# A change to a kernel

A Trainium2 kernel in Tile for eight cores. Each change is traced through the code before it is run; then its result is given, and at the end why.

## The inputs

From the reference program:

~~~python
kernel_name = 'mk_macaron_d1_jaxref_r8_b293f8'
~~~

The reference program's inputs, by name, type and shape, before any split over the cores:

~~~text
L0_attn_x: bfloat16 [2, 2048, 128]
L0_attn_rope_cos: bfloat16 [508, 4]
L0_attn_rope_sin: bfloat16 [508, 4]
L0_attn_wq: bfloat16 [128, 128]
L0_attn_wk: bfloat16 [128, 128]
L0_attn_wv: bfloat16 [128, 128]
L0_attn_wo: bfloat16 [128, 128]
L0_attn_q_norm_w: bfloat16 [8]
L0_attn_k_norm_w: bfloat16 [8]
L0_ffn_gate_w: bfloat16 [8, 128]
L0_ffn_w_gate: bfloat16 [8, 128, 176]
L0_ffn_w_up: bfloat16 [8, 128, 176]
L0_ffn_w_down: bfloat16 [8, 176, 128]
L0_ffn_sw_gate: bfloat16 [128, 176]
L0_ffn_sw_up: bfloat16 [128, 176]
L0_ffn_sw_down: bfloat16 [176, 128]
L0_ffn_shared_gate_w: bfloat16 [1, 128]
~~~

## The kernel

This version passes the check below.

~~~python
import math
import numpy as np
import ml_dtypes
import concourse.tile as tile
import concourse.bass as bass
from concourse import mybir
A = mybir.ActivationFunctionType
O = mybir.AluOpType
AX = mybir.AxisListType
BF = mybir.dt.bfloat16
F16 = mybir.dt.float16
F32 = mybir.dt.float32
I32 = mybir.dt.int32
GROUPS = [list(range(8))]
NCH = 13
SHIFT = 50.0
BG = 1.8
def input_shard_spec():
    return {}
def _selector():
    s = np.zeros((9, NCH * 128), np.float32)
    for i in range(1584):
        s[i // 176, i] = 1.0
    return s.astype(ml_dtypes.bfloat16)
def _rope_pad():
    t = np.zeros((64, 8), np.float32)
    t[:, 0:4] = 1.0
    return t.astype(ml_dtypes.bfloat16)
class Kern:
    def __init__(self, tc, ins, outs, cp, wp, pp):
        self.tc, self.nc, self.ins, self.out = tc, tc.nc, ins, outs[0]
        self.cp, self.wp, self.pp = cp, wp, pp
    def ps(self, tag, shape, dt, name):
        return self.pp.tile(shape, dt, name=name, tag=tag, bufs=3 if tag == "S" else 1)
    def identity(self):
        nc, cp = self.nc, self.cp
        ones = self.ones = cp.tile([128, 128], F32, name="ones")
        nc.gpsimd.memset(ones[:], 1.0)
        self.mhalf = cp.tile([128, 64], F32, name="mhalf")
        nc.gpsimd.memset(self.mhalf[:], -0.5)
        warm = cp.tile([128, 1], F32, name="warm")
        nc.scalar.activation(warm[:], ones[:, 0:1], A.Silu)
        self.id32 = cp.tile([128, 128], F32, name="id32")
        nc.gpsimd.affine_select(out=self.id32[:], in_=ones[:], compare_op=O.is_equal, fill=0.0, base=0,
                                pattern=[[-1, 128]], channel_multiplier=1)
        self.id16 = cp.tile([128, 128], F16, name="id16")
        nc.gpsimd.tensor_copy(self.id16[:], self.id32[:])
        self.idb = cp.tile([128, 128], BF, name="idb")
        nc.gpsimd.tensor_copy(self.idb[:], self.id32[:])
    def consts(self):
        nc, cp, ins = self.nc, self.cp, self.ins
        with self.tc.high_priority():
            self.identity()
        self.x0 = []
        warm = self.pewarm = cp.tile([128, 512], BF, name="pe_warm")
        nc.vector.memset(warm[:], 0.0)
        pw = self.ps("S", [128, 2, 512], F32, "pe_warm_out")
        for _ in range(16):
            nc.tensor.matmul(pw[:, 0, :], warm[:, 0:128], warm[:], start=True, stop=True)
        pids, pida = nc.sync.partition_id(), nc.scalar.partition_id()
        x = ins["L0_attn_x"]
        self.wg = cp.tile([128, NCH * 128], BF, name="wg")
        self.wu = cp.tile([128, NCH * 128], BF, name="wu")
        gw = self.gw = cp.tile([9, 128], BF, name="gw")
        nc.gpsimd.dma_start(out=gw[0:8, :], in_=ins["L0_ffn_gate_w"][:, :])
        nc.gpsimd.dma_start(out=gw[8:9, :], in_=ins["L0_ffn_shared_gate_w"][:, :])
        for h in range(2):
            xb = cp.tile([128, 2, 128], BF, name=f"xb{h}")
            ends = x[h].rearrange("(s q) c -> s q c", q=512)[0::3]
            nc.sync.dma_start(out=xb[:, 0, :], in_=ends[:, bass.ds(pids * 64, 64), :])
            e, pid = (nc.sync, pids) if h else (nc.scalar, pida)
            e.dma_start(out=xb[:, 1, :], in_=x[h, bass.ds(pid * 128 + 512, 128), :])
            self.x0.append(xb)
            if not h:
                for e0 in (0, 4):
                    for eng, w, n in ((nc.scalar, self.wg, "L0_ffn_w_gate"), (nc.sync, self.wu, "L0_ffn_w_up")):
                        eng.dma_start(out=w[:, 176 * e0:176 * e0 + 704].rearrange("p (e i) -> p e i", e=4), in_=ins[n][e0:e0 + 4].rearrange("e h i -> h e i"))
                nc.scalar.dma_start(out=self.wg[:, 1408:1584], in_=ins["L0_ffn_sw_gate"][:, :])
                nc.sync.dma_start(out=self.wu[:, 1408:1584], in_=ins["L0_ffn_sw_up"][:, :])
        self.sel = cp.tile([128, NCH * 128], BF, name="sel")
        nc.vector.memset(self.sel[:], 0.0)
        selt = self.nc.inline_tensor(_selector(), name="selt")
        nc.gpsimd.dma_start(out=self.sel[0:9, :], in_=selt[:, :])
        self.wd = cp.tile([128, NCH, 128], BF, name="wd")
        nc.sync.dma_start(out=self.wd[:, 0:11, :], in_=ins["L0_ffn_w_down"].rearrange("e i h -> (e i) h").rearrange("(c p) h -> p c h", p=128))
        nc.sync.dma_start(out=self.wd[:, 11, :], in_=ins["L0_ffn_sw_down"][0:128, :])
        nc.sync.dma_start(out=self.wd[0:48, 12, :], in_=ins["L0_ffn_sw_down"][128:176, :])
        wraw = self.wraw = cp.tile([128, 4, 128], BF, name="wraw")
        for i, n in enumerate(("wq", "wk", "wv", "wo")):
            nc.sync.dma_start(out=wraw[:, i, :], in_=ins["L0_attn_" + n][:, :])
        nw = cp.tile([128, 2, 8], BF, name="nw")
        for i, n in enumerate(("q_norm_w", "k_norm_w")):
            nc.gpsimd.dma_start(out=nw[:, i, :], in_=ins["L0_attn_" + n][:].unsqueeze(0).broadcast_to([128, 8]))
        dram = self.nc.dram_tensor("rope_tab", [512, 8], BF)
        padt = self.nc.inline_tensor(_rope_pad(), name="rope_pad")
        nc.gpsimd.dma_start(out=dram[0:4, :], in_=padt[0:4, :])
        nc.gpsimd.dma_start(out=dram[4:512, 0:4], in_=ins["L0_attn_rope_cos"][:, :])
        nc.gpsimd.dma_start(out=dram[4:512, 4:8], in_=ins["L0_attn_rope_sin"][:, :])
        pidg = nc.gpsimd.partition_id()
        rb = cp.tile([128, 8], BF, name="rb")
        nc.gpsimd.dma_start(out=rb[0:64, :], in_=padt[:, :])
        nc.gpsimd.dma_start(out=rb[64:128, :], in_=dram[bass.ds(pidg * 64, 64), :])
        self.cos = cp.tile([128, 8], F32, name="cos")
        self.sin = cp.tile([128, 8], F32, name="sin")
        c4 = self.cos[:].rearrange("p (d two) -> p d two", two=2)
        s4 = self.sin[:].rearrange("p (d two) -> p d two", two=2)
        for i in range(2):
            nc.gpsimd.tensor_copy(c4[:, :, i], rb[:, 0:4])
        nc.gpsimd.tensor_scalar(s4[:, :, 0], rb[:, 4:8], -1.0, None, op0=O.mult)
        nc.gpsimd.tensor_copy(s4[:, :, 1], rb[:, 4:8])
        self.wqk = cp.tile([128, 2, 16, 8], F32, name="wqk")
        nc.gpsimd.tensor_scalar(self.wqk[:, 0], nw[:, 0:1, :].broadcast_to([128, 16, 8]), 1.0 / math.sqrt(8.0), None, op0=O.mult)
        nc.gpsimd.tensor_copy(self.wqk[:, 1], nw[:, 1:2, :].broadcast_to([128, 16, 8]))
        self.wcos = cp.tile([128, 2, 16, 8], F32, name="wcos")
        self.wsin = cp.tile([128, 2, 16, 8], F32, name="wsin")
        for a in range(2):
            nc.gpsimd.tensor_tensor(self.wcos[:, a], self.wqk[:, a], self.cos[:].unsqueeze(1).broadcast_to([128, 16, 8]), op=O.mult)
            for i in range(2):
                nc.gpsimd.tensor_tensor(self.wsin[:, a, :, i::2], self.wqk[:, a, :, 1 - i::2], self.sin[:, i::2].unsqueeze(1).broadcast_to([128, 16, 4]), op=O.mult)
        self.qtok, self.ktok, self.vown, self.kall, self.vall, self.kown = [], [], [], [], [], []
        for h in range(2):
            q = cp.tile([128, 2, 4, 4, 32], F16, name=f"qtok{h}")
            k = cp.tile([128, 2, 2, 4, 32], F16, name=f"ktok{h}")
            v = cp.tile([128, 2, 16, 9], F16, name=f"vown{h}")
            nc.gpsimd.memset(q[:], 0.0)
            nc.gpsimd.memset(k[:], 0.0)
            nc.gpsimd.memset(k[:, :, :, :, 16], 1.0)
            nc.gpsimd.memset(v[:, :, :, 8], 1.0)
            self.qtok.append(q)
            self.ktok.append(k)
            self.vown.append(v)
            self.kown.append([cp.tile([128, 256], F16, name=f"kown{h}{t}") for t in range(2)])
            self.kall.append([cp.tile([128, 8, 256], F16, name=f"kall{h}{t}") for t in range(2)])
            self.vall.append(cp.tile([128, 8, 2 * 16 * 9], F16, name=f"vall{h}"))
        self.cTs = [cp.tile([128, 256], F16, name=f"cT{i}") for i in range(2)]
        self.qz = [cp.tile([128, 4, 4, 64], F16, name=f"qz{i}") for i in range(2)]
        for z in self.cTs:
            nc.vector.memset(z[:], 0.0)
        for z in self.qz:
            nc.gpsimd.memset(z[:], 0.0)
        self.nc_ = 0
        self.hold = self.tail = False
        self.gwT = None
    def prep_gate(self):
        nc, cp, gw = self.nc, self.cp, self.gw
        pt = self.ps("pv", [128, 9], BF, "pt_gw")
        nc.tensor.transpose(pt[:], gw[:], self.idb[0:9, 0:9])
        self.gwT = cp.tile([128, 9], BF, name="gwT")
        nc.vector.tensor_copy(self.gwT[:, 0:8], pt[:, 0:8])
        nc.vector.tensor_scalar(self.gwT[:, 8:9], pt[:, 8:9], 0.5, None, op0=O.mult)
    def prep_weights(self):
        nc, cp, wraw = self.nc, self.cp, self.wraw
        pw = self.ps("pv", [128, 4, 128], BF, "pt_w")
        for i in range(4):
            nc.tensor.transpose(pw[:, i, :], wraw[:, i, :], self.idb[:])
        self.wqkvo = cp.tile([128, 512], BF, name="wqkvo")
        nc.vector.tensor_copy(self.wqkvo[:], pw[:].rearrange("p a b -> p (a b)"))
    def rsqrt(self, x, scale, eps, n, pre, power=False, pool=True, fill=()):
        nc, wp = self.nc, self.wp
        v = wp.tile([128, n], F32, name=pre + "_rv", tag=f"rs_v{n}", bufs=2)
        nc.vector.tensor_scalar(v[:], x, scale, eps, op0=O.mult, op1=O.add)
        y = wp.tile([128, n], F32, name=pre + "_rs", tag=f"rs_y{n}", bufs=2)
        if power:
            nc.gpsimd.tensor_tensor(y[:], v[:], self.mhalf[:, 0:n], op=O.pow)
            return y
        sh = wp.tile([128, n], I32, name=pre + "_sh", tag=f"rs_sh{n}", bufs=2)
        nc.vector.tensor_scalar(sh[:], v[:].bitcast(I32), 1, None, op0=O.logical_shift_right)
        nc.vector.tensor_scalar(y[:].bitcast(I32), sh[:], -1.0, float(0x5F3759DF), op0=O.mult, op1=O.add)
        t = wp.tile([128, n], F32, name=pre + "_t", tag=f"rs_t{n}", bufs=2)
        if n > 2 and pool:
            g = nc.gpsimd
            for _ in range(2):
                g.tensor_tensor(t[:], y[:], y[:], op=O.mult)
                g.tensor_tensor(t[:], t[:], v[:], op=O.mult)
                g.tensor_scalar(t[:], t[:], -0.5, 1.5, op0=O.mult, op1=O.add)
                g.tensor_tensor(y[:], y[:], t[:], op=O.mult)
            return y
        fill = iter(fill)
        for _ in range(2):
            nc.vector.tensor_tensor(t[:], y[:], y[:], op=O.mult)
            next(fill, int)()
            nc.vector.scalar_tensor_tensor(t[:], v[:], -0.5, t[:], op0=O.mult, op1=O.mult)
            next(fill, int)()
            nc.vector.scalar_tensor_tensor(y[:], t[:], 1.5, y[:], op0=O.add, op1=O.mult)
            next(fill, int)()
        return y
    def ln_steps(self, x, pre, split, res):
        nc, wp = self.nc, self.wp
        g = nc.gpsimd
        st = wp.tile([128, 2, 6], F32, name=pre + "_st", tag="ln_st", bufs=2)
        mv = wp.tile([128, 2, 2], F32, name=pre + "_mv", tag="ln_mv", bufs=2)
        for j in range(2):
            nc.vector.bn_stats(st[:, j, :], x[:, j, :])
        yield 0.3
        for j in range(2):
            nc.vector.bn_aggr(mv[:, j, :], st[:, j, :])
        rs = self.rsqrt(mv[:, :, 1], 1.0, 1e-5, 2, pre, True)
        yield 0.3, 0.8
        hi = wp.tile([128, 2, 128], F16, name=pre + "_hi", tag="ln_hi", bufs=2)
        if not split:
            for j in range(2):
                nc.vector.tensor_scalar(hi[:, j, :], x[:, j, :], mv[:, j, 0:1], rs[:, j:j + 1], op0=O.subtract, op1=O.mult)
            res.append((hi, None))
            yield 0.4, 0.4
            return
        xn = wp.tile([128, 2, 128], F32, name=pre + "_xn", tag="ln_xn", bufs=2)
        for j in range(2):
            nc.vector.tensor_scalar(xn[:, j, :], x[:, j, :], mv[:, j, 0:1], rs[:, j:j + 1], op0=O.subtract, op1=O.mult)
        yield 0.4
        nc.vector.tensor_copy(hi[:], xn[:])
        lo = wp.tile([128, 2, 128], F16, name=pre + "_lo", tag="ln_lo", bufs=2)
        g.tensor_tensor(lo[:], xn[:], hi[:], op=O.subtract)
        res.append((hi, lo))
        yield 0.3, 0.8
    def gating(self, lg, pre, bg, tag="m"):
        nc, wp = self.nc, self.wp
        e = nc.gpsimd if bg else nc.vector
        t8 = wp.tile([128, 2, 8], F32, name=pre + "_t8", tag="f_t8", bufs=2)
        for j in range(2):
            nc.vector.max(t8[:, j, :], lg[:, j, 0:8])
        yield 0.2
        nb = wp.tile([128, 2], F32, name=pre + "_nb", tag="f_nb", bufs=2)
        e.tensor_tensor(nb[:], t8[:, :, 0], t8[:, :, 1], op=O.add)
        e.tensor_scalar(nb[:], nb[:], -0.5, None, op0=O.mult)
        e.memset(t8[:, :, 2:8], 3.0e38)
        yield 0.3, 0.8
        rp = wp.tile([128, 2, 8], F32, name=pre + "_rp", tag="f_rp", bufs=2)
        for j in range(2):
            nc.vector.match_replace(rp[:, j, :], t8[:, j, :], lg[:, j, 0:8], -3.0e38)
        mk = wp.tile([128, 2, 9], F32, name=pre + "_mk", tag="f_mk", bufs=2)
        e.memset(mk[:], 1.0)
        nc.vector.tensor_tensor(mk[:, :, 0:8], rp[:], lg[:, :, 0:8], op=O.not_equal)
        th = wp.tile([128, 2, 9], F32, name=pre + "_th", tag="f_th", bufs=2)
        for j in range(2):
            nc.scalar.activation(th[:, j, 0:8], lg[:, j, 0:8], A.Tanh, bias=nb[:, j:j + 1], scale=1.0)
        nc.scalar.activation(th[:, :, 8], lg[:, :, 8], A.Tanh)
        yield 0.4, 1.0
        c = wp.tile([128, 2, 9], F16, name=pre + "_c", tag="f_c", bufs=2)
        nc.vector.scalar_tensor_tensor(c[:], th[:], 1.0, mk[:], op0=O.add, op1=O.mult)
        yield 0.2, 0.4
        pc = self.ps(tag, [9, 256], F16, pre + "_pc")
        for j in range(2):
            nc.tensor.transpose(pc[:, j * 128:(j + 1) * 128], c[:, j, :], self.id16[:])
        self.cT = self.cTs[self.nc_ % 2]
        self.nc_ += 1
        nc.vector.tensor_copy(self.cT[0:9, :], pc[:])
        yield 0.6
    def spread(self, cT, pre):
        nc = self.nc
        d = nc.dram_tensor(pre + "_cd", [9, 256], F16)
        nc.sync.dma_start(out=d[:, :], in_=cT[0:9, :])
        cb = self.cp.tile([128, NCH, 256], F16, name=pre + "_cb")
        for e in range(9):
            a, end = 176 * e, 176 * e + 176
            while a < end:
                n = min(end, (a // 128 + 1) * 128) - a
                nc.sync.dma_start(out=cb[a % 128:a % 128 + n, a // 128, :], in_=d[e:e + 1, :].broadcast_to([n, 256]))
                a += n
        return cb
    def ffn_bg(self, x, y, pre):
        bg = True
        nc, wp = self.nc, self.wp
        res = []
        yield from self.ln_steps(x, pre, True, res)
        hi, lo = res[0]
        pt = self.ps("m", [128, 4, 128], F16, pre + "_pt")
        for j in range(2):
            nc.tensor.transpose(pt[:, j, :], hi[:, j, :], self.id16[:])
        xT = wp.tile([128, 4, 128], F16, name=pre + "_xT", tag="f_xT", bufs=2)
        for j in range(2):
            nc.tensor.transpose(pt[:, 2 + j, :], lo[:, j, :], self.id16[:])
        nc.vector.tensor_copy(xT[:], pt[:])
        xhT = xT[:, 0:2, :].rearrange("p a b -> p (a b)")
        yield 0.6, 0.3
        pl = self.ps("m", [128, 2, 16], F32, pre + "_pl")
        for j in range(2):
            nc.tensor.matmul(pl[:, j, 0:9], xT[:, j, :], self.gwT[:], start=True, stop=False)
            nc.tensor.matmul(pl[:, j, 0:9], xT[:, 2 + j, :], self.gwT[:], start=False, stop=True)
        lg = wp.tile([128, 2, 9], F32, name=pre + "_lg", tag="f_lg", bufs=2)
        nc.vector.tensor_copy(lg[:], pl[:, :, 0:9])
        yield 0.6, 0.2
        yield from self.gating(lg, pre, bg)
        cT = self.cT
        hh = wp.tile([128, NCH, 256], F16, name=pre + "_h", tag="f_h", bufs=2)
        cb = self.spread(cT, pre)
        for c0 in range(0, NCH, 2):
            n = min(2, NCH - c0)
            rows = 128 if n == 2 else 48
            def mm(w, rhs, name):
                if self.tail:
                    p = self.ps("S", [128, 2, 512], F32, f"{pre}_{name}{c0}")[:, 0, :]
                    for i in range(n):
                        cc = c0 + i
                        nc.tensor.matmul(p[0:rows, i * 256:(i + 1) * 256], w[:, cc * 128:cc * 128 + rows], rhs, start=True, stop=True)
                    return p[0:rows, 0:n * 256]
                p = self.ps("m", [128, 512], F32, f"{pre}_{name}{c0}")
                self.cols += 512
                for i in range(n):
                    cc = c0 + i
                    nc.tensor.matmul(p[0:rows, i * 256:(i + 1) * 256], w[:, cc * 128:cc * 128 + rows], rhs, start=True, stop=True)
                return p[0:rows, 0:n * 256]
            def tl(name):
                return wp.tile([128, 512], F16, name=f"{pre}_{name}{c0}", tag="f_" + name, bufs=2)[0:rows, 0:n * 256]
            hv = hh[0:rows, c0:c0 + n, :].rearrange("p a b -> p (a b)")
            sg = tl("sgb")
            G = mm(self.wg, xhT, "g")
            if self.tail:
                nc.scalar.activation(sg, G, A.Silu)
                yield 0
                U = mm(self.wu, xhT, "u")
                nc.vector.tensor_tensor(hv, U, sg, op=O.mult)
                yield 0
                continue
            th = tl("th")
            def act(th=th, sg=sg, G=G):
                nc.scalar.activation(th, G, A.Tanh, scale=0.5)
                nc.vector.scalar_tensor_tensor(sg, th, 1.0, G, op0=O.add, op1=O.mult)
            self.deferred.append(act)
            yield 9.0, 1.0
            U = mm(self.wu, xhT, "u")
            nc.vector.scalar_tensor_tensor(hv, U, 0.5, sg, op0=O.mult, op1=O.mult)
            yield 9.0
        for c0 in range(0, NCH, 4):
            m = min(4, NCH - c0)
            rows = 128 if m == 4 else 48
            hv = hh[0:rows, c0:c0 + m, :]
            nc.vector.tensor_tensor(hv, hv, cb[0:rows, c0:c0 + m, :], op=O.mult)
            yield 0.3
        po = self.ps("pv" if self.tail else "m", [128, 2, 128], F32, pre + "_po")
        self.hold = True
        for j in range(2):
            for cc in range(NCH):
                rows = 128 if cc < 12 else 48
                nc.tensor.matmul(po[:, j, :], hh[0:rows, cc, j * 128:(j + 1) * 128], self.wd[0:rows, cc, :], start=(cc == 0), stop=(cc == NCH - 1))
                self.cols += 128
                if cc in (4, 8, 12) and (cc, j) != (12, 1):
                    yield 0.9
        nc.vector.scalar_tensor_tensor(y, po[:], 0.25, x[:], op0=O.mult, op1=O.add)
        self.hold = False
        yield 0.4
    def ffn_fg(self, x, y, pre, power=True, late=False, tail=False):
        nc, wp, V = self.nc, self.wp, self.nc.vector
        st = wp.tile([128, 2, 6], F32, name=pre + "_st", tag="ln_st", bufs=2)
        mv = wp.tile([128, 2, 2], F32, name=pre + "_mv", tag="ln_mv", bufs=2)
        for j in range(2):
            V.bn_stats(st[:, j, :], x[:, j, :])
        for j in range(2):
            V.bn_aggr(mv[:, j, :], st[:, j, :])
        rs = self.rsqrt(mv[:, :, 1], 1.0, 1e-5, 2, pre, power)
        yield
        if self.gwT is None:
            self.prep_gate()
        hi = wp.tile([128, 2, 128], F16, name=pre + "_hi", tag="ln_hi", bufs=2)
        for j in range(2):
            V.tensor_scalar(hi[:, j, :], x[:, j, :], mv[:, j, 0:1], rs[:, j:j + 1], op0=O.subtract, op1=O.mult)
        yield
        pt = self.ps("S" if late else "m", [128, 4, 128], F16, pre + "_pt")
        xT = wp.tile([128, 4, 128], F16, name=pre + "_xT", tag="f_xT", bufs=2)
        for j in range(2):
            nc.tensor.transpose(pt[:, j, :], hi[:, j, :], self.id16[:])
        V.tensor_copy(xT[:, 0:2], pt[:, 0:2])
        xhT = xT[:, 0:2, :].rearrange("p a b -> p (a b)")
        hh = wp.tile([128, NCH, 256], F16, name=pre + "_h", tag="f_h", bufs=2)
        G, S, C, U = {}, {}, {}, {}
        pool = range(7) if late else (2, 4) if tail else ()
        copied = range(7) if late else (1, 2, 3, 4)
        def span(p):
            n = 2 if p < 6 else 1
            return 2 * p, n, 128 if n == 2 else 48
        def issue(p):
            c0, n, rows = span(p)
            gu = G[p] = self.ps("S", [128, 2, 512], F32, f"{pre}_gu{p}")
            for a, w in ((0, self.wg), (1, self.wu)):
                for i in range(n):
                    cc = c0 + i
                    nc.tensor.matmul(gu[0:rows, a, i * 256:(i + 1) * 256], w[:, cc * 128:cc * 128 + rows], xhT, start=True, stop=True)
            S[p] = wp.tile([128, 512], F16, name=f"{pre}_sg{p}", tag="f_sgl" if late else "f_sg", bufs=7)
            nc.scalar.activation(S[p][0:rows, 0:n * 256], gu[0:rows, 0, 0:n * 256], A.Silu)
            U[p] = gu[0:rows, 1, 0:n * 256]
            if p in copied:
                U[p] = wp.tile([128, 512], F16, name=f"{pre}_su{p}", tag="f_su", bufs=7)[0:rows, 0:n * 256]
                nc.scalar.copy(U[p], gu[0:rows, 1, 0:n * 256])
        def mult(p):
            c0, n, rows = span(p)
            hv = hh[0:rows, c0:c0 + n, :].rearrange("p a b -> p (a b)")
            e = nc.gpsimd if p in pool else V
            e.tensor_tensor(hv, U[p], S[p][0:rows, 0:n * 256], op=O.mult)
        def spread(c0, copy=True):
            m = min(4, NCH - c0)
            rows = 128 if m == 4 else 48
            CB = self.ps("S", [128, 2, 512], F32, f"{pre}_cb{c0}")
            cv = CB[:].rearrange("p a b -> p (a b)")
            for i in range(m):
                cc = c0 + i
                nc.tensor.matmul(cv[0:rows, i * 256:(i + 1) * 256], self.sel[:, cc * 128:cc * 128 + rows], self.cT[:], start=True, stop=True)
            C[c0] = cv[0:rows, 0:m * 256]
            if copy:
                cs = wp.tile([128, 4, 256], F16, name=f"{pre}_cs{c0}", tag="f_cs", bufs=2)
                C[c0] = cs[0:rows, 0:m].rearrange("p a b -> p (a b)")
                nc.scalar.copy(C[c0], cv[0:rows, 0:m * 256])
        def weigh(c0):
            m = min(4, NCH - c0)
            rows = 128 if m == 4 else 48
            hv = hh[0:rows, c0:c0 + m, :].rearrange("p a b -> p (a b)")
            V.tensor_tensor(hv, hv, C[c0], op=O.mult)
        def down(c0):
            for j in range(2):
                for cc in range(c0, min(c0 + 4, NCH)):
                    rows = 128 if cc < 12 else 48
                    nc.tensor.matmul(po[j][:, 0:128], hh[0:rows, cc, j * 128:(j + 1) * 128], self.wd[0:rows, cc, :], start=(cc == 0), stop=(cc == 11))
        def low():
            xn = wp.tile([128, 2, 128], F32, name=pre + "_xn", tag="ln_xn", bufs=2)
            for j in range(2):
                V.tensor_scalar(xn[:, j, :], x[:, j, :], mv[:, j, 0:1], rs[:, j:j + 1], op0=O.subtract, op1=O.mult)
            lo = wp.tile([128, 2, 128], F16, name=pre + "_lo", tag="ln_lo", bufs=2)
            V.tensor_tensor(lo[:], xn[:], hi[:], op=O.subtract)
            return lo
        def rest():
            lo = low()
            yield
            pt = self.ps("m", [128, 4, 128], F16, pre + "_pt2")
            for j in range(2):
                nc.tensor.transpose(pt[:, 2 + j, :], lo[:, j, :], self.id16[:])
            V.tensor_copy(xT[:, 2:4], pt[:, 2:4])
            yield 0.6, 0.3
            pl = self.ps("m", [128, 2, 16], F32, pre + "_pl")
            for j in range(2):
                nc.tensor.matmul(pl[:, j, 0:9], xT[:, j, :], self.gwT[:], start=True, stop=False)
                nc.tensor.matmul(pl[:, j, 0:9], xT[:, 2 + j, :], self.gwT[:], start=False, stop=True)
            lg = wp.tile([128, 2, 9], F32, name=pre + "_lg", tag="f_lg", bufs=2)
            V.tensor_copy(lg[:], pl[:, :, 0:9])
            yield 0.6, 0.2
            yield from self.gating(lg, pre, True)
            C["cb"] = self.spread(self.cT, pre)
            yield 0.1, 8.0
        def rest2():
            cb = C["cb"]
            for c0 in range(0, NCH, 4):
                m = min(4, NCH - c0)
                rows = 128 if m == 4 else 48
                hv = hh[0:rows, c0:c0 + m, :]
                V.tensor_tensor(hv, hv, cb[0:rows, c0:c0 + m, :], op=O.mult)
                yield 0.2
            po = self.ps("m", [128, 2, 128], F32, pre + "_po")
            self.hold = True
            for j in range(2):
                for cc in range(NCH):
                    rows = 128 if cc < 12 else 48
                    nc.tensor.matmul(po[:, j, :], hh[0:rows, cc, j * 128:(j + 1) * 128], self.wd[0:rows, cc, :], start=(cc == 0), stop=(cc == NCH - 1))
                    self.cols += 128
                    if cc in (4, 8, 12) and (cc, j) != (12, 1):
                        yield 0.9
            V.scalar_tensor_tensor(y[:], po[:], 0.25, x[:], op0=O.mult, op1=O.add)
            self.hold = False
            yield 0.4, 0.3
        yield
        if late:
            self.rest, self.rest2 = rest, rest2
            for p in range(7):
                issue(p)
                mult(p)
                yield
            return
        pw = self.ps("pv", [128, 512], F32, pre + "_warm")
        def warm(n):
            for _ in range(n):
                nc.tensor.matmul(pw[:, 0:256], self.pewarm[:, 0:128], self.pewarm[:, 0:256], start=True, stop=True)
        issue(0)
        issue(1)
        lo = low()
        for j in range(2):
            nc.tensor.transpose(pt[:, 2 + j, :], lo[:, j, :], self.id16[:])
        issue(2)
        V.tensor_copy(xT[:, 2:4], pt[:, 2:4])
        mult(0)
        pl = self.ps("m", [128, 2, 16], F32, pre + "_pl")
        for j in range(2):
            nc.tensor.matmul(pl[:, j, 0:9], xT[:, j, :], self.gwT[:], start=True, stop=False)
            nc.tensor.matmul(pl[:, j, 0:9], xT[:, 2 + j, :], self.gwT[:], start=False, stop=True)
        lg = wp.tile([128, 2, 9], F32, name=pre + "_lg", tag="f_lg", bufs=2)
        warm(3)
        issue(3)
        V.tensor_copy(lg[:], pl[:, :, 0:9])
        yield
        g = self.gating(lg, pre, False)
        next(g)
        next(g)
        next(g)
        mult(1)
        warm(3)
        issue(4)
        mult(2)
        warm(3)
        issue(5)
        yield
        next(g)
        mult(3)
        run(g)
        warm(3)
        issue(6)
        mult(4)
        warm(3)
        po = [self.ps(t, [128, 512], F32, f"{pre}_po{t}") for t in ("m", "pv")]
        spread(0, False)
        mult(5)
        spread(4)
        mult(6)
        yield
        spread(8)
        weigh(0)
        down(0)
        spread(12, False)
        weigh(4)
        weigh(12)
        down(4)
        down(12)
        yield
        weigh(8)
        down(8)
        for j in range(2):
            V.scalar_tensor_tensor(y[:, j], po[j][:, 0:128], 0.25, x[:, j, :], op0=O.mult, op1=O.add)
        yield
    def qkv(self, x, h, bg):
        nc, wp, e = self.nc, self.wp, self.nc.vector
        pre = f"a{h}"
        if bg:
            res = []
            yield from self.ln_steps(x, pre, False, res)
            hi = res[0][0]
        else:
            st = wp.tile([128, 2, 6], F32, name=pre + "_st", tag="ln_st", bufs=2)
            mv = wp.tile([128, 2, 2], F32, name=pre + "_mv", tag="ln_mv", bufs=2)
            for j in range(2):
                e.bn_stats(st[:, j, :], x[:, j, :])
            for j in range(2):
                e.bn_aggr(mv[:, j, :], st[:, j, :])
            rs = self.rsqrt(mv[:, :, 1], 1.0, 1e-5, 2, pre, True)
            yield
            hi = wp.tile([128, 2, 128], F16, name=pre + "_hi", tag="ln_hi", bufs=2)
            for j in range(2):
                e.tensor_scalar(hi[:, j, :], x[:, j, :], mv[:, j, 0:1], rs[:, j:j + 1], op0=O.subtract, op1=O.mult)
        pt = self.ps("m", [128, 2, 128], F16, pre + "_pt")
        for j in range(2):
            nc.tensor.transpose(pt[:, j, :], hi[:, j, :], self.id16[:])
        xT = wp.tile([128, 2, 128], F16, name=pre + "_xT", tag="a_xT", bufs=2)
        nc.vector.tensor_copy(xT[:], pt[:])
        yield 0.6, 0.3
        raw = wp.tile([128, 2, 384], F32, name=pre + "_raw", tag="a_raw", bufs=1)
        sq = wp.tile([128, 2, 256], F32, name=pre + "_sq", tag="a_sq", bufs=1)
        if bg:
            for j in range(2):
                p = self.ps("m", [128, 512], F32, f"{pre}_qkv{j}")
                nc.tensor.matmul(p[:, 0:384], xT[:, j, :], self.wqkvo[:, 0:384], start=True, stop=True)
                nc.vector.tensor_copy(raw[:, j], p[:, 0:384])
                yield 0.8
            nc.gpsimd.tensor_copy(self.vown[h][:, :, :, 0:8], raw[:, :, 256:384].rearrange("p j (h d) -> p j h d", d=8))
            nc.vector.tensor_tensor(sq[:], raw[:, :, 0:256], raw[:, :, 0:256], op=O.mult)
            yield 0.4
        else:
            ps = [self.ps("m", [128, 512], F32, pre + "_qkv0"), self.ps("pv", [128, 512], F32, pre + "_qkv1")]
            for j in range(2):
                nc.tensor.matmul(ps[j][:, 0:384], xT[:, j, :], self.wqkvo[:, 0:384], start=True, stop=True)
        ph = "p (h d) -> p h d"
        def roped(a):
            src = [(raw[:, j] if bg or not a else ps[j][:])[:, 128 * a:128 * a + 128].rearrange(ph, d=8) for j in range(2)]
            pr = wp.tile([128, 2, 16, 8], F32, name=f"{pre}{a}_pr", tag="a_pr", bufs=4)
            t1 = wp.tile([128, 16, 8], F32, name=f"{pre}{a}_t1", tag="a_t1", bufs=2)
            t2 = wp.tile([128, 16, 8], F32, name=f"{pre}{a}_t2", tag="a_t2", bufs=2)
            ops = [(t1[:], src[0], self.wcos[:, a], O.mult)]
            ops += [(t2[:, :, i::2], src[0][:, :, 1 - i::2], self.wsin[:, a, :, i::2], O.mult) for i in range(2)]
            ops += [(pr[:, 1], src[1], self.wqk[:, a], O.mult), (pr[:, 0], t1[:], t2[:], O.add)]
            return pr, [lambda o=o, x=x, y=y, op=op: e.tensor_tensor(o, x, y, op=op) for o, x, y, op in ops]
        kr, kops = roped(1)
        if not bg:
            for j in range(2):
                nc.scalar.activation(sq[:, j, :], ps[j][:, 0:256], A.Square)
                for f in (kops[0:3], kops[3:4])[j]:
                    f()
            for j in range(2):
                nc.scalar.copy(raw[:, j, 0:128], ps[j][:, 0:128])
            for j in range(2):
                nc.scalar.copy(self.vown[h][:, j, :, 0:8], ps[j][:, 256:384].rearrange("p (h d) -> p h d", d=8))
            kops[4]()
            yield
        ss = wp.tile([128, 2, 2, 16], F32, name=pre + "_ss", tag="a_ss", bufs=2)
        for a in range(2):
            nc.vector.tensor_reduce(ss[:, a], sq[:, :, 128 * a:128 * a + 128].rearrange("p j (h d) -> p j h d", d=8), axis=AX.X, op=O.add)
        qr, qops = roped(0)
        rs = self.rsqrt(ss[:].rearrange("p a j h -> p (a j h)"), 0.125, 1e-6, 64, pre, False, bg, () if bg else qops)
        rs = rs[:].rearrange("p (a j h) -> p a j h", a=2, j=2)
        if not bg:
            yield
        if bg:
            yield 0.6
            for f in kops:
                f()
            yield 0.6
            for f in qops:
                f()
            yield 0.6, 2.0
        for j in range(2):
            o = self.ktok[h][:, j].rearrange("p t g c -> p (t g) c")[:, :, 0:16].rearrange("p a (s d) -> p a s d", s=2)
            e.tensor_tensor(o, kr[:, j].rearrange("p (a s) d -> p a s d", s=2), rs[:, 1, j].rearrange("p (a s) -> p a s", s=2).unsqueeze(3).broadcast_to([128, 8, 2, 8]), op=O.mult)
        if bg:
            yield 0.4, 0.5
            pk = self.ps("m", [128, 2, 256], F16, pre + "_pk")
            pk = [pk[:, t] for t in range(2)]
        else:
            pk = [self.ps(tag, [128, 256], F16, f"{pre}_pk{tag}")[:] for tag in ("m", "pv")]
        for t in range(2):
            for j in range(2):
                nc.tensor.transpose(pk[t][:, j * 128:(j + 1) * 128], self.ktok[h][:, j, t].rearrange("p g c -> p (g c)"), self.id16[:])
        for t in range(2):
            nc.vector.tensor_copy(self.kown[h][t][:], pk[t])
        self.exchange(h)
        yield 0.8
        for hg in range(4):
            t, s = divmod(hg, 2)
            sl = slice(8 * s, 8 * s + 8)
            v = qr[:].rearrange("p j (t g s) d -> p j t g s d", t=2, g=4)[:, :, t, :, s, :]
            e.tensor_tensor(self.qtok[h][:, :, hg, :, sl], v, rs[:, 0].rearrange("p j (t g s) -> p j t g s", t=2, g=4)[:, :, t, :, s].unsqueeze(3).broadcast_to([128, 2, 4, 8]), op=O.mult)
            if not hg and not bg:
                yield
        yield 0.6, 0.3
    def qT(self, h, hg, name, pool, tag):
        nc = self.nc
        pq = self.ps("m", [128, 256], F16, f"{name}_pq")
        for j in range(2):
            nc.tensor.transpose(pq[:, j * 128:(j + 1) * 128], self.qtok[h][:, j, hg].rearrange("p g c -> p (g c)"), self.id16[:])
        t = pool.tile([128, 256], F16, name=name, tag=tag, bufs=8)
        nc.vector.tensor_copy(t[:], pq[:])
        return t
    def exchange(self, h):
        ka, ko, va, vo = self.kall[h], self.kown[h], self.vall[h], self.vown[h]
        with self.tc.collective(replica_groups=GROUPS, shared_outs=[ka[0][:], va[:], ka[1][:]], sems=3) as cc:
            parts = [(ka[0][:], ko[0][:]), (va[:], vo[:].rearrange("p j h d -> p (j h d)")), (ka[1][:], ko[1][:])]
            n = [cc.remote_dma_broadcast_einops(o, i, remote_sem=s, repeat="R p f -> S p R f") for s, (o, i) in zip(cc.sems, parts)]
            for s, (o, _), c in zip(cc.sems, parts, n):
                cc.wait_inc(s, c, acquire=[o])
    def max_hg(self, h, hg):
        nc = self.nc
        t = hg // 2
        first = not (h or hg)
        qz = self.qz[self.nz % 2]
        self.nz += 1
        if first:
            q0 = self.ps("m", [128, 256], F16, f"q0{h}{hg}_pq")
            for j in range(2):
                nc.tensor.transpose(q0[:, j * 128:(j + 1) * 128], self.qtok[h][:, j, hg].rearrange("p g c -> p (g c)"), self.id16[:])
        else:
            q0 = self.qT(h, hg, f"q0{h}{hg}", self.wp, "q0")
        for g in range(4):
            sl = slice(32 * g, 32 * g + 32)
            cp = nc.vector.tensor_copy if first else nc.gpsimd.tensor_copy
            cp(qz[sl, :, g, :], q0[sl, :].rearrange("p (k c) -> p k c", k=4))
        yield 0.6, 1.4
        m8 = self.wp.tile([128, 4, 2], F32, name=f"m8{h}{hg}", tag="m8", bufs=3)
        blk = lambda k, p: qz[:, k, 2 * p:2 * p + 2, :].rearrange("p a b -> p (a b)")
        ks = self.kall[h][t][:, 0, 64:128]
        if first:
            pm = [self.ps("S", [128, 2, 512], F32, f"pm{h}{hg}{p}")[:, 0, :] for p in range(2)]
            for p in range(2):
                nc.tensor.matmul(pm[p], blk(1, p), self.kall[h][t][:, :, 64:128], start=True, stop=True)
            pn = self.ps("S", [128, 2, 512], F32, f"pn{h}{hg}")[:, 0, 0:384].rearrange("p (a b) -> p a b", a=6)
        else:
            for p in range(2):
                pm = self.ps("m", [128, 512], F32, f"pm{h}{hg}{p}")
                self.cols += 512
                nc.tensor.matmul(pm[:], blk(1, p), self.kall[h][t][:, :, 64:128], start=True, stop=True)
                nc.vector.reduce_max(m8[:, 0, p:p + 1], pm[:], axis=AX.X)
                yield 0.9
            pn = self.ps("m", [128, 6, 64], F32, f"pn{h}{hg}")[:]
        for i, k in enumerate((3, 0, 2)):
            for p in range(2):
                nc.tensor.matmul(pn[:, 2 * i + p, :], blk(k, p), ks, start=True, stop=True)
        for p in range(2 if first else 0):
            nc.vector.reduce_max(m8[:, 0, p:p + 1], pm[p], axis=AX.X)
        nc.vector.tensor_reduce(m8[:, 1:4].rearrange("p a b -> p (a b)"), pn, axis=AX.X, op=O.max)
        e = nc.vector if first else nc.gpsimd
        q = self.qtok[h]
        for u in range(2):
            for half in range(2):
                e.tensor_scalar(q[64 * half:64 * half + 64, :, hg, u::2, 16], m8[64 * u:64 * u + 64, 2 - 2 * half:4 - 2 * half, :],
                                -1.0, -SHIFT, op0=O.mult, op1=O.add)
        if not first:
            yield 0.9, 1.0
        self.qt[h, hg] = self.qT(h, hg, f"qT{h}{hg}", self.wp, "qT")
        yield 0.6, 0.3
    def finish_hg(self, h, hg):
        nc, wp = self.nc, self.wp
        t, s = divmod(hg, 2)
        ot = wp.tile([128, 256], F32, name=f"ot{h}{hg}", tag="t_ot", bufs=2)
        nc.vector.tensor_copy(ot[:], self.pv)
        yield 0.35
        pot = self.ps("m", [128, 2, 4, 32], F32, f"pot{h}{hg}")
        for j in range(2):
            nc.tensor.transpose(pot[:, j].rearrange("p g c -> p (g c)"), ot[:, j * 128:(j + 1) * 128], self.id32[:])
        rl = self.rl[:, h, hg]
        nc.vector.reciprocal(rl, pot[:, :, :, 8])
        nc.vector.tensor_tensor(self.at[h][:, :, t, :, s, :], pot[:, :, :, 0:8], rl.unsqueeze(3).broadcast_to([128, 2, 4, 8]), op=O.mult)
        yield 0.5
    def project(self, h):
        nc, wp = self.nc, self.wp
        pa = self.ps("m", [128, 2, 128], F16, f"pa{h}")
        for j in range(2):
            nc.tensor.transpose(pa[:, j, :], self.at[h][:, j].rearrange("p t g s d -> p (t g s d)"), self.id16[:])
        aT = wp.tile([128, 2, 128], F16, name=f"aT{h}", tag="t_aT", bufs=2)
        nc.vector.tensor_copy(aT[:], pa[:])
        yield 0.6, 0.4
        pw = self.ps("m", [128, 2, 128], F32, f"pw{h}")
        for j in range(2):
            nc.tensor.matmul(pw[:, j, :], aT[:, j, :], self.wqkvo[:, 384:512], start=True, stop=True)
        nc.vector.tensor_tensor(self.x2[h][:], pw[:], self.x1[h][:], op=O.add)
        yield 0.6, 0.4
    def scores(self, h, hg, r):
        nc = self.nc
        t = hg // 2
        qT = self.qt[h, hg]
        S = [self.ps("S", [128, 2, 512], F32, f"S{h}{hg}{r}{sp}") for sp in range(2)]
        for j in range(2):
            for g in range(4):
                nc.tensor.matmul(S[g // 2][:, g % 2, j * 256:(j + 1) * 256], self.kall[h][t][32 * g:32 * g + 32, r, j * 128:(j + 1) * 128],
                                 qT[32 * g:32 * g + 32, :], start=True, stop=True, tile_position=(32 * g, 0))
        return S
    def exps(self, h, hg, r, S):
        P = []
        for sp in range(2):
            p = self.wp.tile([128, 2, 512], BF, name=f"P{h}{hg}{r}{sp}", tag="P", bufs=6)
            self.nc.scalar.activation(p[:], S[sp][:], A.Exp)
            P.append(p)
            if not sp:
                self.flush()
        return P
    def busy(self):
        self.nc.tensor.matmul(self.pvb[:, 256:512], self.pewarm[:, 0:128], self.pewarm[:, 0:256], start=False, stop=False, skip_group_check=True)
        self.cols += 256
    def flush(self):
        for f in self.deferred:
            f()
        self.deferred.clear()
    def step(self, bg, force=False):
        self.flush()
        self.force = force
        return next(bg, 9.0)
    def values(self, h, hg, r, P):
        t, s = divmod(hg, 2)
        v = self.vall[h][:, r, :].rearrange("p (j h d) -> p j h d", j=2, d=9)
        for j in range(2):
            for g in range(4):
                self.nc.tensor.matmul(self.pv[32 * g:32 * g + 9, :], v[:, j, 8 * t + 2 * g + s, :], P[g // 2][:, g % 2, j * 256:(j + 1) * 256],
                                      start=(r == 0 and j == 0), stop=(r == 7 and j == 1), tile_position=(0, 32 * g))
    def attention(self, bg):
        seq = [(h, hg, r) for h in range(2) for hg in range(4) for r in range(8)]
        S = self.scores(*seq[0])
        prev = fin = None
        for i, (h, hg, r) in enumerate(seq):
            self.now = i
            self.urgent = seq[min(i + 5, len(seq) - 1)][0:2] not in self.qt
            left = BG
            late = bool(self.deferred)
            P = self.exps(h, hg, r, S)
            if i + 1 < len(seq):
                n = seq[i + 1]
                while (n[0], n[1]) not in self.qt:
                    self.step(bg, True)
                S = self.scores(*n)
            if fin:
                run(fin)
                self.finished.add(done)
                left -= 0.9
                fin = None
            elif not late:
                left -= self.step(bg)
            if prev is not None:
                self.values(*prev)
                if prev[2] == 7:
                    while self.hold:
                        self.step(bg, True)
                    done = prev[0:2]
                    fin = self.finish_hg(*done)
                    next(fin)
            prev = (h, hg, r, P)
            self.now = i + 0.5
            while left >= 0.6:
                left -= self.step(bg)
            while self.cols < 768:
                self.busy()
            self.cols = 0
        self.values(*prev)
        self.flush()
        while self.hold:
            self.step(bg, True)
        self.force = True
    def attention_exact(self, h):
        nc, wp = self.nc, self.wp
        for hg in range(4):
            nc.vector.memset(self.qtok[h][:, :, hg, :, 16], 0.0)
            q0 = self.qT(h, hg, f"qX{h}{hg}", wp, "q0")
            em = wp.tile([128, 2, 2, 4], F32, name=f"em{h}{hg}", tag="em", bufs=2)
            for g in range(4):
                for j in range(2):
                    for p in range(2):
                        pm = self.ps("S", [128, 2, 512], F32, f"em{h}{hg}{g}{j}{p}")
                        for i in range(2):
                            r0 = 4 * p + 2 * i
                            nc.tensor.matmul(pm[:, i, :], q0[32 * g:32 * g + 32, 128 * j:128 * j + 128],
                                             self.kall[h][hg // 2][32 * g:32 * g + 32, r0:r0 + 2, :], start=True, stop=True, tile_position=(32 * g, 0))
                        nc.vector.reduce_max(em[:, p, j, g:g + 1], pm[:].rearrange("p a b -> p (a b)"), axis=AX.X)
            nc.vector.tensor_tensor(em[:, 0], em[:, 0], em[:, 1], op=O.max)
            nc.vector.tensor_scalar(self.qtok[h][:, :, hg, :, 16], em[:, 0], -1.0, None, op0=O.mult)
            self.qt[h, hg] = self.qT(h, hg, f"qE{h}{hg}", self.wp, "qT")
            for r in range(8):
                self.values(h, hg, r, self.exps(h, hg, r, self.scores(h, hg, r)))
            for _ in self.finish_hg(h, hg):
                pass
    def check(self):
        nc, cp = self.nc, self.cp
        rl = self.rl[:].rearrange("p a b c d -> p (a b c d)")
        ok = cp.tile([128, 64], F32, name="ok")
        nc.vector.tensor_scalar(ok[:], rl, 1.0e-36, None, op0=O.is_ge)
        nc.vector.scalar_tensor_tensor(ok[:], rl, 1.0e25, ok[:], op0=O.is_le, op1=O.mult)
        cnt = cp.tile([128, 1], F32, name="okc")
        nc.vector.reduce_sum(cnt[:], ok[:], axis=AX.X)
        all_ = cp.tile([128, 8], F32, name="okall")
        with self.tc.collective(replica_groups=GROUPS, shared_outs=[all_[:]], sems=1) as cc:
            (s,) = cc.sems
            n = cc.remote_dma_broadcast_einops(all_[:].rearrange("p (r f) -> p r f", r=8), cnt[:], remote_sem=s, repeat="R p f -> S p R f")
            cc.wait_inc(s, n, acquire=[all_[:]])
        yield
        tot = cp.tile([128, 1], F32, name="oktot")
        nc.vector.reduce_sum(tot[:], all_[:], axis=AX.X)
        pc = self.ps("m", [1, 1], F32, "okp")[:]
        nc.tensor.matmul(pc, tot[:], self.ones[:, 0:1], start=True, stop=True)
        self.bad = cp.tile([1, 1], I32, name="bad")
        nc.vector.tensor_scalar(self.bad[:], pc, -1.0, 65536.0, op0=O.mult, op1=O.add)
        yield
    def warm(self, n):
        for _ in range(n):
            self.nc.tensor.matmul(self.pw[:, 0, 0:256], self.pewarm[:, 0:128], self.pewarm[:, 0:256], start=True, stop=True)
    def chain(self, *gens):
        for g in gens:
            yield from g
    def output(self, h, name=""):
        nc = self.nc
        ya = self.cp.tile([128, 8, 256], BF, name=f"yall{h}{name}")
        with self.tc.collective(replica_groups=GROUPS, shared_outs=[ya[:]], sems=1) as cc:
            (s,) = cc.sems
            n = cc.remote_dma_broadcast_einops(ya[:], self.y[:, h].rearrange("p j c -> p (j c)"), remote_sem=s, repeat="R p f -> S p R f")
            cc.wait_inc(s, n, acquire=[ya[:]])
        yv = ya[:].rearrange("p r (j c) -> p r j c", j=2)
        o = self.out[h]
        e = (nc.sync, nc.scalar, nc.gpsimd) if h else (nc.sync, nc.sync, nc.sync)
        e[0].dma_start(out=o[512:1536].rearrange("(r p) c -> p r c", p=128), in_=yv[:, :, 1, :])
        e[1].dma_start(out=o[0:512].rearrange("(r p) c -> p r c", p=64), in_=yv[0:64, :, 0, :])
        e[2].dma_start(out=o[1536:2048].rearrange("(r p) c -> p r c", p=64), in_=yv[64:128, :, 0, :])
def run(g):
    for _ in g:
        pass
def kernel(tc, ins, outs):
    with tc.sbuf_pool(name="cp", bufs=1) as cp, tc.sbuf_pool(name="wp", bufs=2) as wp, tc.psum_pool(name="pp", bufs=1) as pp:
        k = Kern(tc, ins, outs, cp, wp, pp)
        k.qt, k.nz, k.finished, k.deferred, k.now, k.force, k.cols, k.urgent = {}, 0, set(), [], 0, False, 0, False
        k.at = [cp.tile([128, 2, 2, 4, 2, 8], F16, name=f"at{h}") for h in range(2)]
        k.x1 = [cp.tile([128, 2, 128], F32, name=f"x1{h}") for h in range(2)]
        k.x2 = [cp.tile([128, 2, 128], F32, name=f"x2{h}") for h in range(2)]
        k.y = cp.tile([128, 2, 2, 128], BF, name="yb")
        k.rl = cp.tile([128, 2, 4, 2, 4], F32, name="rl")
        k.consts()
        E = mybir.EngineType
        def merge(*gens):
            gens, ready, main, last = list(gens), {g: 0.0 for g in gens}, gens[0], None
            while gens:
                if k.hold:
                    g = last
                else:
                    able = [g for g in gens if k.force or ready[g] <= k.now]
                    if not able:
                        yield 9.0
                        continue
                    g = main if k.urgent and main in able else able[0]
                c = next(g, None)
                last = g
                gens.remove(g)
                if c is None:
                    continue
                gens.append(g)
                c, d = c if isinstance(c, tuple) else (c, 0.0)
                ready[g] = k.now + d
                yield c
        def batch1(rest):
            yield from rest
            yield from k.rest2()
            yield from k.qkv(k.x1[1], 1, True)
        def maxes(h, hgs):
            for hg in hgs:
                yield from k.max_hg(h, hg)
        def batch0():
            while (0, 3) not in k.finished:
                yield 0.0, 0.5
            yield from k.project(0)
            yield from k.ffn_bg(k.x2[0], k.y[:, 0], "f20")
            k.output(0)
            yield 0.1
        def work(rest):
            yield from merge(maxes(0, (1, 2, 3)), batch1(rest))
            yield from merge(maxes(1, range(4)), batch0())
        def adv(g, n=1):
            for _ in range(n):
                next(g, None)
        nc = tc.nc
        with tc.manual_schedule(engines={E.PE, E.Activation, E.DVE}):
            run(k.ffn_fg(k.x0[0], k.x1[0], "f10", False))
            qa = k.qkv(k.x1[0], 0, False)
            fb = k.ffn_fg(k.x0[1], k.x1[1], "f11", True, True)
            adv(qa)
            k.prep_weights()
            for g, n in ((fb, 1), (qa, 1), (fb, 1), (qa, 1), (fb, 1), (qa, 1), (fb, 5), (qa, 1), (fb, 2)):
                adv(g, n)
            adv(qa)
            gm = k.max_hg(0, 0)
            adv(gm)
            ex = wp.tile([128, 1], F32, name="exp_set")
            nc.scalar.activation(ex[:], k.id32[:, 0:1], A.Exp)
            run(qa)
            run(fb)
            rest = k.rest()
            k.pw = k.ps("pv", [128, 2, 256], F32, "pe_warm_head")
            k.warm(16)
            run(gm)
            adv(rest)
            k.pvb = k.ps("pv", [128, 512], F32, "pv")
            nc.vector.memset(k.pvb[:], 0.0)
            k.pv = k.pvb[:, 0:256]
            bg = work(rest)
            k.attention(bg)
            k.tail = True
            k.pw = k.ps("S", [128, 2, 512], F32, "pe_warm_tail")
            k.warm(4)
            fin, pr = k.finish_hg(1, 3), k.project(1)
            ft = k.ffn_fg(k.x2[1], k.y[:, 1], "f21", tail=True)
            ck = k.check()
            for g, n in ((fin, 4), (fin, 4), (pr, 3), (pr, 6), (ft, 0), (ck, 12), (ft, 0)):
                adv(g)
                k.warm(n)
            run(bg)
            adv(ft)
            adv(ft)
            adv(ft)
            adv(ck)
            run(ft)
        bad = nc.values_load(k.bad[0:1, 0:1], min_val=0, max_val=65536)
        with tc.If(bad != 0):
            for h in range(2):
                k.pv = k.ps("pv", [128, 256], F32, f"pvx{h}")[:]
                nc.vector.memset(k.pv, 0.0)
                k.attention_exact(h)
                run(k.project(h))
                run(k.ffn_fg(k.x2[h], k.y[:, h], f"g2{h}"))
            k.output(0, "x")
        k.output(1)
~~~

## The check

Each version is built for the chip and then run in the instruction-level simulator with its race detector on. The run must end, and the outputs must be finite and agree with the reference within bounds. A version can fail by a data race, a semaphore race, a deadlock, NaN or inf, wrong values, a read of memory that it has not written, or a refusal by the build. The simulator fills memory that was never written with NaN and refuses most reads of bytes that still belong to an earlier tile. Tile gives a tile its slot at its first write; tiles of one tag take their slots in the order in which the code first writes them, while other ready work may be reordered; a deadlock over slots is found when the kernel is built.

## Change 1, to the kernel above

~~~diff
--- before.py
+++ after.py
@@ -479,23 +479,23 @@
             nc.tensor.matmul(pl[:, j, 0:9], xT[:, 2 + j, :], self.gwT[:], start=False, stop=True)
         lg = wp.tile([128, 2, 9], F32, name=pre + "_lg", tag="f_lg", bufs=2)
         warm(3)
-        issue(3)
         V.tensor_copy(lg[:], pl[:, :, 0:9])
-        yield
         g = self.gating(lg, pre, False)
         next(g)
         next(g)
         next(g)
+        issue(3)
+        yield
         mult(1)
         warm(3)
         issue(4)
+        next(g)
         mult(2)
+        yield
+        run(g)
         warm(3)
         issue(5)
-        yield
-        next(g)
         mult(3)
-        run(g)
         warm(3)
         issue(6)
         mult(4)
@@ -831,6 +831,7 @@
         nc.vector.reduce_sum(tot[:], all_[:], axis=AX.X)
         pc = self.ps("m", [1, 1], F32, "okp")[:]
         nc.tensor.matmul(pc, tot[:], self.ones[:, 0:1], start=True, stop=True)
+        yield
         self.bad = cp.tile([1, 1], I32, name="bad")
         nc.vector.tensor_scalar(self.bad[:], pc, -1.0, 65536.0, op0=O.mult, op1=O.add)
         yield
@@ -945,6 +946,7 @@
             run(bg)
             adv(ft)
             adv(ft)
+            adv(ck)
             adv(ft)
             adv(ck)
             run(ft)
~~~

### Trace

1. The hunks.
- ffn_fg: `issue(3)` moves below three `next(g)` calls (tag "S", f_sg, f_su). A `yield` moves from after the lg copy to after `issue(3)`.
- ffn_fg: the fourth `next(g)` moves between `issue(4)` and `mult(2)`. A `yield` and `run(g)` follow `mult(2)`, ahead of `issue(5)` (tags f_c, "m", buffer cT).
- check: a new `yield` separates the `okp` matmul from `bad` (tag "m", one slot).
- kernel: an extra `adv(ck)` stands between two `adv(ft)`.

2. Is gating still split where intended? Its yields follow the max, nb, tanh, c and cT copy. Three calls end after both Tanh activations, the fourth writes `c`, and `run(g)` transposes `c` into `pc` and copies to cT. `spread(0, False)`, the first reader of `self.cT`, stands after `run(g)`. The cT value is therefore written before its use.

3. Do the ffn_fg yield counts still suit the driver? Old: rs, hi, pre-issue, lg, issue(5), mult(6), down(12), end, which is 8. New: rs, hi, pre-issue, issue(3), mult(2), mult(6), down(12), end, also 8. In f21 the loop makes two advances. After `run(bg)`, advances three and four reach the pre-issue yield and the yield after `issue(3)`. Advance five stops after `mult(2)`, and `run(ft)` finishes the rest. f10 and g2 use `run` only, and f11 returns at the `late` branch.

4. Does check complete? The loop's `adv(ck)` emits the collective. The new `adv(ck)` emits tot and the okp matmul. The last one emits `self.bad`, before `values_load(k.bad[0:1, 0:1]...)`. Three advances meet three segments, so `k.bad` exists and is written.

5. Could the single "m" slot be caught in a cycle, now that okp stays live across an ft segment? The order of "m" in f21 is pt, pl, okp, pc, then po. pl's last reader, `V.tensor_copy(lg[:], pl[:, :, 0:9])`, is issued before the okp matmul. The intervening ft segment has mult(1), warm(3), issue(4), the c operation and mult(2), using "S", "pv" and SBUF but no "m". Then bad reads okp on DVE, and the pc transposes come in `run(g)`. On PE: okp matmul, issue(4), transposes. On DVE: tot, mult(1), c, bad, cT copy. Every wait points backward in emission order. A `run(g)` placed before `bad` would have closed a cycle, but the yield after `mult(2)` prevents it.

6. Can the three "S" slots block? gu0, gu1 and gu2 fill them. gu3, gu4 and gu5 each need a slot released: gu0's U is PSUM and is read by `mult(0)`, which precedes `issue(3)`; gu1's and gu2's U are copied by ACT inside `issue(1)` and `issue(2)`. gu6 needs one more, and gu3's U is likewise copied inside `issue(3)`. The late `mult(3)` reads only f_sg and f_su tiles, so it does not hold PSUM. CB0 takes gu4's slot, CB4 waits on `mult(5)`, emitted before `spread(4)`. CB8 waits on `mult(6)`, emitted before `spread(8)`. These match the order before.

7. Does moving `issue(3)` behind Tanh block ACT? Tanh waits on nb, which waits on the max operations, the lg copy and the pl matmuls. The PE order has pl before `issue(3)`, so Tanh depends on nothing of gu3. Silu(3) then follows Tanh and waits on earlier PE work. There is no cycle. Table sets change cost only, since the Trainium skill's ScalarE page says a load is placed before each activation that needs one.

8. Could the pv tag collide? f21_warm is first written by `warm(3)`, after pvb's reader, `nc.vector.tensor_copy(ot[:], self.pv)`, and after bg's po. The last `warm(3)` follows `mult(4)` and precedes the `po` list, so the pv po is written after it.

9. Is any reordered SBUF access wrong? Tail pool multiplies are p = 2 and 4. Both are in `copied = (1, 2, 3, 4)`, so GpSimd reads SBUF only. `weigh(0)` and `weigh(4)` follow all the mult calls in code, and the tracked dependency on hh orders GpSimd against DVE. f_sg and f_su have 7 slots for at most 7 tiles per pass, in unchanged order. No new tile size appears, so space is unchanged.

10. Does the collective cause a cross-core cycle? Its send was emitted on the loop's `adv(ck)`, before tot, on every core, and its data comes only from rl. The tot and okp operations move earlier relative to mult(1) and issue(4), but no other core's count send depends on these. PE may idle longer without being blocked for ever.

11. Ranking: no fault was found. The riskiest new access is okp live in "m" across an ft segment. It is closed by the `yield` between `mult(2)` and `run(g)`, with `adv(ck)` before `run(ft)`. The forecast is a pass with unchanged arithmetic.

Verdict before the run: it passes the check (chance of passing: 93 in 100).

### Result

The version passed the check.

## Why change 1 passed

A near version deadlocked:

~~~text
concourse.bass_interp.DeadlockException: Deadlock detected!
Tile f21_pc_3030 (needed by I-3031, InstMatmult from kernel.py::243) is waiting for a slot of tag 'm' of pool 'pp' (bufs=1); all of that tag's slots are held by okp_3012.
If the tiles on a line above must be live at the same time, raise bufs= for their tag or give some of them another tag.
Core 0, ins I-3032, InstMatmult from kernel.py::243 deadlocked waiting for instruction I-3031, InstMatmult from kernel.py::243 to start in instruction I-3032
Core 0, ins I-3033, InstTensorCopy from kernel.py::246 deadlocked waiting for instruction I-3031, InstMatmult from kernel.py::243 to complete in instruction I-3033
[cut]
~~~

From that version to this one:

~~~diff
--- before.py
+++ after.py
@@ -492,9 +492,9 @@
         next(g)
         mult(2)
+        yield
         run(g)
         warm(3)
         issue(5)
         mult(3)
-        yield
         warm(3)
         issue(6)
~~~

The riskiest spot is tag "m", which has one slot. The change splits `check` so that `okp` is written by its matmul in one `adv(ck)` and read by the `self.bad` operation only in the next.

Between them runs one segment of `ft`. In this version that segment ends at the `yield` after `mult(2)`. The next `adv(ck)`, the third of `ck` in all, then issues the DVE read of `okp` that frees the slot. Only afterwards does `run(ft)` reach `run(g)`, whose transposes first write `pc` and whose DVE copy fills `self.cT[0:9, :]`.

The near version had the `yield` after `mult(3)`, so `run(g)` ran inside the segment. I-3031 needed a slot for `f21_pc_3030`, held by `okp_3012`. I-3033, the InstTensorCopy at `kernel.py::246`, waited for I-3031. Under `manual_schedule` for PE, Activation and DVE, the `self.bad` read stood behind that copy on DVE, so the slot could not be freed. The message names the holder and the waiters. The place of the `bad` read in the cycle comes from the code, as the printed part of the message does not name it.

The deciding rule comes from the message, the task's slot rule and the code's `manual_schedule`: on an engine under `manual_schedule`, with bufs=1, the holder's last reader must be issued ahead of anything on its own engine that waits on the next tile.

On a chip. No chip run of this version is shown, and a pass in the simulator leaves that open.

The trace in hindsight. The forecast was right. Step 5 decided it: it lists "m" as pt, pl, okp, pc, puts `bad` before the cT copy on DVE, and says a `run(g)` ahead of `bad` would close a cycle. The near version's message bears that out.

Recounted: 8 yields before and 8 after; two `ft` advances in the loop, three after `run(bg)`; three `check` segments for three advances; "S" reuse by gu3 to gu6, then CB0, CB4 and CB8. Step 6 leaves out CB12, which can take CB0's slot, closed by `weigh(0)`, issued before `spread(12, False)`.

The pass settles the doubts of steps 6, 7, 8 and 10 about blocking in the build and the simulator only.

To carry over. When a generator is split so that a tile in a one-slot PSUM tag stays live across another generator's segment, list that segment's first writes to the tag. Check that the tile's last reader is issued before them and before any operation on its own engine that depends on them.
